# A change to a kernel

A Trainium2 kernel in raw Bass. Each change is traced through the code before it is run; then its result is given, and at the end why.

## The inputs

The reference program's inputs, by name, type and shape:

~~~text
x: float32 [8, 112, 512]
ctx_1024: float32 [8, 375, 256]
L0_attn_wq: float32 [512, 512]
L0_attn_wk: float32 [512, 512]
L0_attn_wv: float32 [512, 512]
L0_attn_wo: float32 [512, 512]
L0_xattn_Wq: float32 [512, 2048]
L0_xattn_Wk: float32 [256, 2048]
L0_xattn_Wv: float32 [256, 2048]
L0_xattn_Wo: float32 [2048, 512]
L0_xattn_gq: float32 [128]
L0_xattn_gk: float32 [128]
L0_ffn_gate_w: float32 [8, 512]
L0_ffn_gate_bias: float32 [8]
L0_ffn_shared_gw: float32 [1408, 512]
L0_ffn_shared_dw: float32 [512, 704]
L0_ffn_up_w: float32 [8, 704, 512]
L0_ffn_down_w: float32 [8, 512, 352]
~~~

## The kernel

This version passes the check below. Parts that the changes do not touch are left out, as marked.

~~~python
from contextlib import ExitStack
import concourse.bass as bass
from concourse import mybir
F32 = mybir.dt.float32
F32R = mybir.dt.float32r
U32 = mybir.dt.uint32
ALU = mybir.AluOpType
ACT = mybir.ActivationFunctionType
AX_X = mybir.AxisListType.X
P = 128
BANK = 512
B, T, D = 8, 112, 512
TOK = B * T
DC = D // P
HALF = B // 2
HT = HALF * T
# ... lines 17 to 19 left out
SA_HEADS, SA_DH, WINDOW = 16, 32, 64
QUAD = P // SA_DH
QUADS = SA_HEADS // QUAD
SA_SCALE = float(SA_DH) ** -0.5
XA_HEADS, XA_DH = 16, 128
KV, CD = 375, 256
CC = CD // P
KT_N = 3
KT = KV // KT_N
KVP = KV + 1
PAIRS = XA_HEADS // 2
PW = 2 * XA_DH
# ... lines 32 to 37 left out
def hold(eng, sem, i, per, n):
    if isinstance(i, int) and i * per + n <= 0:
        return
    eng.wait_ge(sem, i * per + n)
# ... lines 42 to 54 left out
def three_products(pe, out, st_hi, st_lo, mv_hi, mv_lo, first, last):
    pe.matmul(out, st_hi, mv_hi, start=first, stop=False)
    pe.matmul(out, st_lo, mv_hi, start=False, stop=False)
    return pe.matmul(out, st_hi, mv_lo, start=False, stop=last)
def layer_norm_stages(nc, env, sem):
    resid, st, mv, rstd, half = env["resid"], env["ln_stats"], env["ln_mv"], env["ln_rstd"], env["neg_half"]
# ... lines 61 to 76 left out
def turn_stages(nc, env, sem, bank):
    resid, hi, lo, ident = env["resid"], env["xT_hi"], env["xT_lo"], env["ident"]
    view = bank[:, 0:DC * T].rearrange("p (c t) -> p c t", c=DC)
    def turn(pe, b):
# ... lines 81 to 83 left out
        for c in range(DC):
            mm = pe.transpose(bank[:, c * T:(c + 1) * T], resid[0:T, b, c * P:(c + 1) * P], ident[0:T, 0:T])
# ... lines 86 to 96 left out
def self_attention(nc, env, xT, x, ctxT, wvT, w_quads):
    LAG, HEAD = 4, 5
    N = QUADS * B
    resid, xT_hi, xT_lo, ident = env["resid"], env["xT_hi"], env["xT_lo"], env["ident"]
    ctx_hi, ctx_lo = env["ctx_hi"], env["ctx_lo"]
    with ExitStack() as es:
# ... lines 103 to 108 left out
        wv_raw = sb("wv_raw", [P, DC, D])
        wv_hi, wv_lo = sb("wv_hi", [P, DC, D], F32R), sb("wv_lo", [P, DC, D], F32R)
        w_raw = sb("w_raw", [P, 3, D])
        w_hi, w_lo = sb("w_hi", [P, 3, D], F32R), sb("w_lo", [P, 3, D], F32R)
        V = sb("V", [P, B, D])
# ... lines 114 to 116 left out
        probs = sb("probs", [P, 4, QUAD, T])
        probsT = sb("probsT", [P, 2, QUAD * T])
        o_nat = sb("o_nat", [P, 2, P])
        oT_hi, oT_lo = sb("oT_hi", [P, 2, T], F32R), sb("oT_lo", [P, 2, T], F32R)
        row_max, neg_max = sb("row_max", [P, 4, QUAD]), sb("neg_max", [P, 4, QUAD])
        row_sum, inv_sum = sb("row_sum", [P, 4, QUAD]), sb("inv_sum", [P, 4, QUAD])
        scores_ps = ps("scores_ps", [P, QUAD, BANK])
        probsT_ps = ps("probsT_ps", [P, BANK])
        o_ps = ps("o_ps", [P, BANK])
        y_ps = ps("y_ps", [P, BANK])
# ... lines 127 to 131 left out
        sem = {n: es.enter_context(nc.semaphore("sa_" + n)) for n in names}
# ... lines 133 to 139 left out
            hold(pool, sem["y_ready"], i, B, B * q)
# ... lines 141 to 147 left out
        def _(sp):
# ... lines 149 to 155 left out
            sp.dma_start(ctx_raw[:], ctxT[:, :, B // 2 * KV:B * KV]).then_inc(sem["ctx_loaded"], 16)
            with sp.Fori(1, QUADS) as q:
                sp.wait_ge(sem["qk_lo_done"], q)
                sp.dma_start(w_raw[:, 0:2, :], w_quads[q, :, 0:2, :]).then_inc(sem["qk_loaded"], 16)
                sp.wait_ge(sem["wo_lo_done"], q)
                sp.dma_start(w_raw[:, 2, :], w_quads[q, :, 2, :]).then_inc(sem["wo_loaded"], 16)
        @block.gpsimd
        def _(pool):
# ... lines 164 to 174 left out
            pool.tensor_copy(wv_hi[:], wv_raw[:]).then_inc(sem["wv_hi_done"], 1)
            split_qk_hi(pool, 0, 0)
            split_wo_hi(pool, 0, 0)
            for half in range(2):
# ... lines 179 to 182 left out
                pool.tensor_tensor(ctx_lo[:, :, cols], ctx_raw[:], ctx_hi[:, :, cols].bitcast(F32),
                                   ALU.subtract).then_inc(sem["ctx_lo_done"], 1)
# ... lines 185 to 191 left out
        def _(act):
            act.wait_ge(sem["xT_loaded"], 16)
            for c in range(DC):
                act.copy(xT_hi[:, c, :], xT_raw[:, c, :]).then_inc(sem["xT_hi_done"], 1)
            for b in range(B):
                act.wait_ge(sem["v_ready"], b + 1)
                act.copy(V[0:T, b, :], scores_ps[0:T, b % QUAD, :]).then_inc(sem["v_copied"], 1)
            def proj_out(i, p):
# ... lines 200 to 202 left out
                act.copy(dst[:, g * HT:(g + 1) * HT], proj_ps[:, 0:HT]).then_inc(sem["proj_copied"], 1)
            proj_out(0, 0)
            proj_out(0, 1)
            def slot(s, i):
                u = s - 4
                if u >= 0:
                    hold(act, sem["oT_ready"], i, B, u + 1)
                    hold(act, sem["y_ready"], i, B, u - 1)
                    act.copy(oT_hi[:, u % 2, :], o_ps[:, 0:T]).then_inc(sem["oT_hi_done"], 1)
                u = s - 2
                if 0 <= u < N:
                    hold(act, sem["probsT_ready"], i, B, u + 1)
                    hold(act, sem["o_ready"], i, B, u - 1)
                    act.copy(probsT[0:T, u % 2, :], probsT_ps[0:T, 0:QUAD * T]).then_inc(sem["probsT_copied"], 1)
# ... lines 217 to 220 left out
                if u < N:
                    hold(act, sem["negmax_ready"], i, B, u + 1)
                    hold(act, sem["probsT_ready"], i, B, u - 3)
                    for r in range(QUAD):
                        act.activation(probs[0:T, u % 4, r, :], masked[0:T, u % 2, r, :], ACT.Exp,
                                       bias=neg_max[0:T, u % 4, r:r + 1], scale=SA_SCALE,
                                       accum_out=row_sum[0:T, u % 4, r:r + 1]).then_inc(sem["exp_done"], 1)
            run_slots(act, slot, HEAD, LAG, QUADS)
        @block.vector
        def _(dve):
            dve.wait_ge(sem["wv_hi_done"], 1)
            dve.tensor_tensor(wv_lo[:], wv_raw[:], wv_hi[:].bitcast(F32), ALU.subtract).then_inc(sem["wv_lo_done"], 1)
            for c in range(DC):
                dve.wait_ge(sem["xT_hi_done"], c + 1)
                dve.tensor_tensor(xT_lo[:, c, :], xT_raw[:, c, :], xT_hi[:, c, :].bitcast(F32),
                                  ALU.subtract).then_inc(sem["xT_lo_done"], 1)
            def split_qk_lo(i, q):
                hold(dve, sem["qk_hi_done"], i, 1, q + 1)
                dve.tensor_tensor(w_lo[:, 0:2, :], w_raw[:, 0:2, :], w_hi[:, 0:2, :].bitcast(F32),
                                  ALU.subtract).then_inc(sem["qk_lo_done"], 1)
            def split_wo_lo(i, q):
                hold(dve, sem["wo_hi_done"], i, 1, q + 1)
                dve.tensor_tensor(w_lo[:, 2, :], w_raw[:, 2, :], w_hi[:, 2, :].bitcast(F32),
                                  ALU.subtract).then_inc(sem["wo_lo_done"], 1)
# ... lines 245 to 248 left out
            def slot(s, i):
                u = s - 4
                if u >= 0:
                    hold(dve, sem["oT_hi_done"], i, B, u + 1)
                    dve.tensor_tensor(oT_lo[:, u % 2, :], o_ps[:, 0:T], oT_hi[:, u % 2, :].bitcast(F32),
                                      ALU.subtract).then_inc(sem["oT_lo_done"], 1)
# ... lines 255 to 257 left out
                if u < N:
                    hold(dve, sem["scores_ready"], i, B, u + 1)
                    hold(dve, sem["exp_done"], i, QUAD * B, QUAD * (u - 1))
                    dve.tensor_tensor(masked[0:T, u % 2], scores_ps[0:T, :, 0:T], mask[0:T],
                                      ALU.add).then_inc(sem["masked_done"], 1)
                    hold(dve, sem["masked_done"], i, B, u + 1)
                    dve.tensor_reduce(row_max[0:T, u % 4, :], masked[0:T, u % 2], AX_X, ALU.max).then_inc(sem["max_ready"], 1)
                    hold(dve, sem["max_ready"], i, B, u + 1)
                    dve.tensor_scalar(neg_max[0:T, u % 4, :], row_max[0:T, u % 4, :], -SA_SCALE, None,
                                      ALU.mult).then_inc(sem["negmax_ready"], 1)
# ... lines 268 to 270 left out
                if 0 <= u < N:
                    hold(dve, sem["exp_done"], i, QUAD * B, QUAD * (u + 1))
                    dve.reciprocal(inv_sum[0:T, u % 4, :], row_sum[0:T, u % 4, :]).then_inc(sem["inv_ready"], 1)
                u = s - 3
                if 0 <= u < N:
                    hold(dve, sem["o_ready"], i, B, u + 1)
                    hold(dve, sem["inv_ready"], i, B, u + 1)
                    hold(dve, sem["oT_ready"], i, B, u - 1)
                    dve.tensor_tensor(o_nat[0:T, u % 2, :].rearrange("p (h d) -> p h d", h=QUAD),
                                      o_ps[0:T, 0:P].rearrange("p (h d) -> p h d", h=QUAD),
                                      inv_sum[0:T, u % 4, :].unsqueeze(2).broadcast_to([T, QUAD, SA_DH]),
                                      ALU.mult).then_inc(sem["o_scaled"], 1)
                u = s - 4
                if u >= 0:
                    hold(dve, sem["y_ready"], i, B, u + 1)
                    hold(dve, sem["y_added"], i, B, u)
                    dve.tensor_tensor(resid[0:T, u % B, :], resid[0:T, u % B, :], y_ps[0:T, :],
                                      ALU.add).then_inc(sem["y_added"], 1)
            run_slots(dve, slot, HEAD, LAG, QUADS)
        @block.tensor
        def _(pe):
            pe.wait_ge(sem["wv_lo_done"], 1)
            pe.wait_ge(sem["xT_lo_done"], DC)
            for b in range(B):
                if b >= QUAD:
                    pe.wait_ge(sem["v_copied"], b - QUAD + 1)
                cols = slice(b * T, (b + 1) * T)
                for c in range(DC):
                    mm = three_products(pe, scores_ps[0:T, b % QUAD, :], xT_hi[:, c, cols], xT_lo[:, c, cols],
                                        wv_hi[:, c, :], wv_lo[:, c, :], c == 0, c == DC - 1)
                mm.then_inc(sem["v_ready"], 1)
            def project(i, p):
                hold(pe, sem["qk_lo_done"], i, 1, p // 4 + 1)
                hold(pe, sem["proj_copied"], i, 4, p)
                g = p // 2 % 2
                for c in range(DC):
                    w = slice(c * P, (c + 1) * P)
                    mm = three_products(pe, proj_ps[:, 0:HT], w_hi[:, p % 2, w], w_lo[:, p % 2, w],
                                        xT_hi[:, c, g * HT:(g + 1) * HT], xT_lo[:, c, g * HT:(g + 1) * HT],
                                        c == 0, c == DC - 1)
                mm.then_inc(sem["proj_ready"], 1)
            project(0, 0)
            project(0, 1)
            pe.wait_ge(sem["v_copied"], B)
            pe.wait_ge(sem["consts_set"], 7)
            def slot(s, i):
# ... lines 317 to 321 left out
                if u < N:
                    hold(pe, sem["proj_copied"], i, 4, 4 * (u // B) + 2 * (u % B // HALF) + 2)
                    hold(pe, sem["masked_done"], i, B, u)
                    cols = slice(u % B * T, (u % B + 1) * T)
                    for r in range(QUAD):
                        rows = slice(r * SA_DH, (r + 1) * SA_DH)
                        mm = pe.matmul(scores_ps[0:T, r, 0:T], qT[rows, cols], kT[rows, cols], start=True, stop=True)
                    mm.then_inc(sem["scores_ready"], 1)
                u = s - 2
                if 0 <= u < N:
                    hold(pe, sem["exp_done"], i, QUAD * B, QUAD * (u + 1))
                    hold(pe, sem["probsT_copied"], i, B, u)
                    for r in range(QUAD):
                        mm = pe.transpose(probsT_ps[0:T, r * T:(r + 1) * T], probs[0:T, u % 4, r, :], ident[0:T, 0:T])
                    mm.then_inc(sem["probsT_ready"], 1)
                p = proj_in(s)
                if p is not None:
                    project(i, p)
                u = s - 3
                if 0 <= u < N:
                    hold(pe, sem["probsT_copied"], i, B, u + 1)
                    hold(pe, sem["oT_lo_done"], i, B, u)
                    for r in range(QUAD):
                        head = (i + u // B) * P + r * SA_DH
                        mm = pe.matmul(o_ps[0:T, r * SA_DH:(r + 1) * SA_DH], probsT[0:T, u % 2, r * T:(r + 1) * T],
                                       V[0:T, u % B, bass.ds(head, SA_DH)], start=True, stop=True)
                    mm.then_inc(sem["o_ready"], 1)
                u = s - 4
                if u >= 0:
                    hold(pe, sem["wo_lo_done"], i, 1, u // B + 1)
                    hold(pe, sem["oT_lo_done"], i, B, u + 1)
                    hold(pe, sem["y_added"], i, B, u)
                    three_products(pe, y_ps[0:T, :], oT_hi[:, u % 2, :], oT_lo[:, u % 2, :], w_hi[:, 2, :], w_lo[:, 2, :],
                                   True, True).then_inc(sem["y_ready"], 1)
            run_slots(pe, slot, HEAD, LAG, QUADS)
def cross_attention(nc, env, w_pairs, gains):
    LAG, HEAD = 3, 3
    N = PAIRS * B
    resid, xT_hi, xT_lo, ident = env["resid"], env["xT_hi"], env["xT_lo"], env["ident"]
    ctx_hi, ctx_lo = env["ctx_hi"], env["ctx_lo"]
    with ExitStack() as es:
# ... lines 363 to 366 left out
        wq_raw, wk_raw, wv_raw, wo_raw = (sb("wq_raw", [P, DC, PW]), sb("wk_raw", [P, CC, PW]),
                                          sb("wv_raw", [P, CC, PW]), sb("wo_raw", [P, 2, D]))
        wq_hi, wq_lo = sb("wq_hi", [P, DC, PW], F32R), sb("wq_lo", [P, DC, PW], F32R)
        wk_hi, wk_lo = sb("wk_hi", [P, CC, PW], F32R), sb("wk_lo", [P, CC, PW], F32R)
        wv_hi, wv_lo = sb("wv_hi", [P, CC, PW], F32R), sb("wv_lo", [P, CC, PW], F32R)
        wo_hi, wo_lo = sb("wo_hi", [P, 2, D], F32R), sb("wo_lo", [P, 2, D], F32R)
# ... lines 373 to 375 left out
        q_ms, q_scale = sb("q_ms", [P, 2, 2, HALF]), sb("q_scale", [P, 2, 2, HALF])
        k_sq, k_hat = sb("k_sq", [P, KT_N * PW]), sb("k_hat", [P, KT_N * PW])
        k_ss, k_ms, k_inv = sb("k_ss", [P, 2 * KT_N]), sb("k_ms", [P, 2 * KT_N]), sb("k_inv", [P, 2 * KT_N])
        sum_eps = sb("sum_eps", [P, 2 * KT_N])
        kT_hi, kT_lo = sb("kT_hi", [P, 2, KVP], F32R), sb("kT_lo", [P, 2, KVP], F32R)
        V = sb("V", [P, 4, KT_N * PW])
        probs = sb("probs", [P, 2, 2, KV])
        probsT = sb("probsT", [P, 2, 2, KT_N * T])
        oT_hi, oT_lo = sb("oT_hi", [P, 2, 2, T], F32R), sb("oT_lo", [P, 2, 2, T], F32R)
        row_max, bias = sb("row_max", [P, 2, 2]), sb("bias", [P, 2, 2])
        row_sum, inv_sum = sb("row_sum", [P, 2, 2]), sb("inv_sum", [P, 2, 2])
        k01_ps = ps("k01_ps", [P, BANK])
        kv2_ps = ps("kv2_ps", [P, BANK])
        v01_ps = ps("v01_ps", [P, BANK])
        turn_ps = ps("turn_ps", [P, 2, BANK])
        scores_ps = ps("scores_ps", [P, 2, BANK])
        y_ps = ps("y_ps", [P, BANK])
        names = """wq_loaded wk_loaded wv_loaded wo_loaded gains_loaded gain_ready pads_set
            wq_hi_done wq_lo_done wk_hi_done wk_lo_done wv_hi_done wv_lo_done wo_hi_done wo_lo_done
            q_ready q_hi_done q_sq_done q_lo_done qss_ready qms_done q_scale_done
            k_ready k_sq_done kss_done kms_done kinv_done khat_done v_ready v_copied
            kT_ready kT_hi_done kT_lo_done scores_ready max_done bias_ready exp_done inv_done probs_done
            probsT_ready probsT_0_done probsT_1_done o_ready oT_hi_done oT_lo_done y_ready y_added""".split()
        sem = {n: es.enter_context(nc.semaphore("xa_" + n)) for n in names + LN_SEMS + TURN_SEMS}
        ln_stats, ln_power, ln_apply = layer_norm_stages(nc, env, sem)
        turn, turn_high, turn_low = turn_stages(nc, env, sem, y_ps)
        block = es.enter_context(nc.Block())
        def split_hi(pool, i, q, name, raw, hi, done, per, count):
            hold(pool, sem[name + "_loaded"], i, 16, 16 * (q + 1))
            hold(pool, sem[done], i, per, count)
            round_high(pool, hi[:], raw[:], env["zero"]).then_inc(sem[name + "_hi_done"], 1)
        def split_lo(dve, i, q, name, raw, hi, lo):
            hold(dve, sem[name + "_hi_done"], i, 1, q + 1)
            dve.tensor_tensor(lo[:], raw[:], hi[:].bitcast(F32), ALU.subtract).then_inc(sem[name + "_lo_done"], 1)
        def proj_after(s):
            p = {1: 2, 2: 3, 5: 4, 6: 5}.get(s % B)
            if p is None or 4 * (s // B) + p >= 4 * PAIRS:
                return None
            return 4 * (s // B) + p
        def squares_after(s):
            k = {3: 1, 7: 2}.get(s % B)
            if k is None or 2 * (s // B) + k >= 2 * PAIRS:
# ... lines 418 to 420 left out
        def _(sp):
            loads = ((wk_raw, "wk", slice(4 * PW, 6 * PW)), (wv_raw, "wv", slice(6 * PW, 8 * PW)),
                     (wq_raw, "wq", slice(0, 4 * PW)), (wo_raw, "wo", slice(8 * PW, 12 * PW)))
            for raw, name, cols in loads:
                sp.dma_start(raw[:].rearrange("p a n -> p (a n)"), w_pairs[0, :, cols]).then_inc(sem[name + "_loaded"], 16)
                if name == "wq":
                    sp.dma_start(gain_in[:], gains).then_inc(sem["gains_loaded"], 16)
            with sp.Fori(1, PAIRS) as q:
# ... lines 429 to 432 left out
        @block.gpsimd
        def _(pool):
            pool.memset(kT_hi[:, :, KV:KVP].bitcast(F32), 0.0).then_inc(sem["pads_set"], 1)
            pool.memset(kT_lo[:, :, KV:KVP].bitcast(F32), 0.0).then_inc(sem["pads_set"], 1)
            pool.memset(sum_eps[:], XA_DH * RMS_EPS).then_inc(sem["pads_set"], 1)
            split_hi(pool, 0, 0, "wk", wk_raw, wk_hi, "k_ready", B, 0)
            split_hi(pool, 0, 0, "wv", wv_raw, wv_hi, "v_ready", 2 * B, 0)
            split_hi(pool, 0, 0, "wq", wq_raw, wq_hi, "q_ready", 4, 0)
            pool.wait_ge(sem["gains_loaded"], 16)
            pool.tensor_scalar(gain[:], gain_in[:, 0:1], gain_in[:, 1:2], XA_SCALE * XA_DH, ALU.mult,
                               ALU.mult).then_inc(sem["gain_ready"], 1)
            ln_power(pool)
            def query_scale(i, k):
                g = k % 2
                hold(pool, sem["qms_done"], i, 2, k + 1)
                hold(pool, sem["exp_done"], i, 2 * B, B * (k - 1))
                pool.tensor_tensor(q_scale[0:T, g], q_ms[0:T, g], env["neg_half"][0:T, 0:2 * HALF].rearrange(
                    "p (a b) -> p a b", a=2), ALU.pow).then_inc(sem["q_scale_done"], 1)
# ... lines 451 to 458 stand in the diff
                    pool.tensor_tensor(k_ms[0:KT, :], k_ss[0:KT, :], sum_eps[0:KT, :], ALU.add).then_inc(sem["kms_done"], 1)
                    hold(pool, sem["kms_done"], i, B, u + 1)
                    hold(pool, sem["khat_done"], i, 2 * B, 2 * u)
                    pool.tensor_tensor(k_inv[0:KT, :], k_ms[0:KT, :], env["neg_half"][0:KT, 0:2 * KT_N],
                                       ALU.pow).then_inc(sem["kinv_done"], 1)
                u = s - 1
                if 0 <= u < N:
                    hold(pool, sem["inv_done"], i, B, u + 1)
                    pool.tensor_tensor(probs[0:T, u % 2], probs[0:T, u % 2],
                                       inv_sum[0:T, u % 2, :].unsqueeze(2).broadcast_to([T, 2, KV]),
                                       ALU.mult).then_inc(sem["probs_done"], 1)
                if s % B == 3 and s // B + 1 < PAIRS:
                    q = s // B + 1
                    split_hi(pool, i, q, "wq", wq_raw, wq_hi, "q_ready", 4, 4 * q)
# ... lines 473 to 478 stand in the diff
                if s == 0:
                    query_scale(0, 0)
            run_slots(pool, slot, HEAD, LAG, PAIRS)
        @block.scalar
        def _(act):
            def queries_out(i, p):
                g, h = p // 2 % 2, p % 2
                hold(act, sem["q_ready"], i, 4, p + 1)
                act.activation(qT_hi[:, h, g * HT:(g + 1) * HT], y_ps[:, 0:HT], ACT.Copy,
                               scale=gain[:, 0:1]).then_inc(sem["q_hi_done"], 1)
                if h == 0:
# ... lines 490 to 499 stand in the diff
                    hold(act, sem["kss_done"], i, B, u)
# ... lines 501 to 506 stand in the diff
                    hold(act, sem["probsT_ready"], i, B, u - 1)
                    for h in range(2):
                        act.activation(probs[0:T, u % 2, h, :], scores_ps[0:T, h, 0:KV], ACT.Exp,
# ... lines 510 to 534 stand in the diff
                if s == 0:
                    for b in range(B):
                        turn_high(act, b)
                    act.wait_ge(sem["gain_ready"], 1)
                    queries_out(0, 0)
                    queries_out(0, 1)
            run_slots(act, slot, HEAD, LAG, PAIRS)
        @block.vector
        def _(dve):
            ln_stats(dve)
            split_lo(dve, 0, 0, "wk", wk_raw, wk_hi, wk_lo)
            split_lo(dve, 0, 0, "wv", wv_raw, wv_hi, wv_lo)
            ln_apply(dve)
            def queries_out(i, p):
                g, h = p // 2 % 2, p % 2
                cols = slice(g * HT, (g + 1) * HT)
                hold(dve, sem["q_sq_done"], i, 4, p + 1)
                dve.scalar_tensor_tensor(out=qT_lo[:, h, cols], in0=y_ps[:, 0:HT], scalar=gain[:, 0:1],
                                         in1=qT_hi[:, h, cols].bitcast(F32), op0=ALU.mult,
                                         op1=ALU.subtract).then_inc(sem["q_lo_done"], 1)
            def mean_squares(i, k):
                hold(dve, sem["qss_ready"], i, 2, k + 1)
                hold(dve, sem["q_scale_done"], i, 2, k - 1)
# ... lines 558 to 572 stand in the diff
                    hold(dve, sem["kms_done"], i, B, u)
                    dve.tensor_reduce(k_ss[0:KT, :], k_sq[0:KT, :].rearrange("p (a d) -> p a d", d=XA_DH), AX_X,
# ... lines 575 to 589 stand in the diff
                    hold(dve, sem["kT_ready"], i, B, u)
                    dve.tensor_tensor(k_hat[0:KT, 0:2 * PW].rearrange("p (a d) -> p a d", d=XA_DH),
                                      k01_ps[0:KT, :].rearrange("p (a d) -> p a d", d=XA_DH),
                                      k_inv[0:KT, 0:4].unsqueeze(2).broadcast_to([KT, 4, XA_DH]),
                                      ALU.mult).then_inc(sem["khat_done"], 1)
                    dve.tensor_tensor(k_hat[0:KT, 2 * PW:3 * PW].rearrange("p (a d) -> p a d", d=XA_DH),
# ... lines 596 to 626 stand in the diff
                k = squares_after(s)
                if k is not None:
                    mean_squares(i, k)
                if s == 0:
                    for b in range(B):
                        turn_low(dve, b)
                    split_lo(dve, 0, 0, "wq", wq_raw, wq_hi, wq_lo)
                    dve.wait_ge(sem["gain_ready"], 1)
                    queries_out(0, 0)
                    queries_out(0, 1)
                    mean_squares(0, 0)
            run_slots(dve, slot, HEAD, LAG, PAIRS)
        @block.tensor
        def _(pe):
            def project(out, u, tile, w_hi, w_lo):
                cols = slice(u % B * KV + tile * KT, u % B * KV + (tile + 1) * KT)
                for c in range(CC):
                    mm = three_products(pe, out, ctx_hi[:, c, cols], ctx_lo[:, c, cols], w_hi[:, c, :], w_lo[:, c, :],
                                        c == 0, c == CC - 1)
                return mm
            def queries(i, p):
                g, h = p // 2 % 2, p % 2
                hold(pe, sem["wq_lo_done"], i, 1, p // 4 + 1)
                hold(pe, sem["q_lo_done"], i, 4, p)
                for c in range(DC):
                    w = slice(h * XA_DH, (h + 1) * XA_DH)
                    mm = three_products(pe, y_ps[:, 0:HT], wq_hi[:, c, w], wq_lo[:, c, w],
                                        xT_hi[:, c, g * HT:(g + 1) * HT], xT_lo[:, c, g * HT:(g + 1) * HT],
                                        c == 0, c == DC - 1)
                mm.then_inc(sem["q_ready"], 1)
            def sum_squares(i, k):
                hold(pe, sem["q_sq_done"], i, 4, 2 * k + 2)
                hold(pe, sem["q_lo_done"], i, 4, 2 * k + 2)
                for h in range(2):
                    for b in range(HALF):
                        at = h * HALF + b
                        mm = pe.matmul(y_ps[0:T, at:at + 1], q_sq[:, h, b * T:(b + 1) * T], env["ones"][:, 0:1],
# ... lines 664 to 669 stand in the diff
                    hold(pe, sem["oT_lo_done"], i, B, u - 1)
                    for h in range(2):
                        for t in range(KT_N):
# ... lines 673 to 686 stand in the diff
                    hold(pe, sem["q_lo_done"], i, 4, 4 * (u // B) + 2 * (u % B // HALF) + 2)
                    hold(pe, sem["exp_done"], i, 2 * B, 2 * u)
                    cols = slice(u % B * T, (u % B + 1) * T)
                    for h in range(2):
                        mm = three_products(pe, scores_ps[0:T, h, 0:KVP], qT_hi[:, h, cols], qT_lo[:, h, cols],
                                            kT_hi[:, h, :], kT_lo[:, h, :], True, True)
                    mm.then_inc(sem["scores_ready"], 1)
                u = s - 2
                if 0 <= u < N:
                    hold(pe, sem["probs_done"], i, B, u + 1)
                    if s - 1 < N:
                        hold(pe, sem["kT_lo_done"], i, B, u + 2)
                    else:
                        hold(pe, sem["oT_lo_done"], i, B, u)
                    for h in range(2):
                        for t in range(KT_N):
                            mm = pe.transpose(turn_ps[0:KT, h, t * T:(t + 1) * T], probs[0:T, u % 2, h, t * KT:(t + 1) * KT],
                                              ident[0:T, 0:T])
# ... lines 705 to 737 stand in the diff
                    queries(i, p)
                if k is not None:
                    hold(pe, sem["y_added"], i, B, s - 2)
                    sum_squares(i, k)
                if s == 0:
                    for b in range(B):
                        turn(pe, b)
                    pe.wait_ge(sem["turn_lo"], B)
                    queries(0, 0)
                    queries(0, 1)
                    sum_squares(0, 0)
            def read_out(s, i):
                hold(pe, sem["y_added"], i, B, s - 3)
                p, k = proj_after(s - 1), squares_after(s - 1)
                if p is not None:
                    hold(pe, sem["q_lo_done"], i, 4, p + 1)
                if k is not None:
                    hold(pe, sem["qms_done"], i, 2, k + 1)
            pe.wait_ge(sem["pads_set"], 3)
            run_slots(pe, slot, HEAD, LAG, PAIRS)
def experts(nc, env, gateT, gate_bias, w_up, w_down, out):
    resid, xT_hi, xT_lo = env["resid"], env["xT_hi"], env["xT_lo"]
    E = EXPERTS
    with ExitStack() as es:
# ... lines 762 to 778 left out
        y_ps = ps("y_ps", [P, 2, BANK])
        turn_ps = ps("turn_ps", [P, BANK])
        logit_ps = ps("logit_ps", [P, BANK])
        names = """gate_loaded up_loaded down_loaded iota_set logits_ready logits_exp router up_hi_done up_lo_done down_hi_done
            down_lo_done up_ready silu_done mul_done h_hi_done h_lo_done y_ready share_set y_added out_ln out_mean out_pow
            out_done stored""".split()
        sem = {n: es.enter_context(nc.semaphore("ex_" + n)) for n in names + LN_SEMS + TURN_SEMS}
# ... lines 786 to 788 left out
        turn, turn_high, turn_low = turn_stages(nc, env, sem, turn_ps)
        block = es.enter_context(nc.Block())
        @block.sync
        def _(sp):
# ... lines 793 to 801 left out
            for b in range(B):
                sp.wait_ge(sem["out_done"], b + 1)
                sp.dma_start(out[b], resid[0:T, b, :]).then_inc(sem["stored"], 16)
            sp.wait_ge(sem["stored"], 16 * B)
        @block.gpsimd
        def _(pool):
# ... lines 808 to 810 left out
            with pool.Fori(0, UNITS_E) as e:
                pool.wait_ge(sem["up_hi_done"], e + 1)
                pool.tensor_tensor(up_lo[:], up_raw[:], up_hi[:].bitcast(F32), ALU.subtract).then_inc(sem["up_lo_done"], 1)
                pool.wait_ge(sem["down_loaded"], e * 32 + 32)
                pool.wait_ge(sem["y_ready"], e * B)
                round_high(pool, down_hi[:, 0:2, :], down_raw[:, 0:2, :], env["zero"]).then_inc(sem["down_hi_done"], 1)
                round_high(pool, down_hi[0:HID - 2 * P, 2, :], down_raw[0:HID - 2 * P, 2, :], env["zero"]).then_inc(sem["down_hi_done"], 1)
                for j in range(UPS):
# ... lines 819 to 824 left out
                    pool.tensor_tensor(h_lo[0:m, c, cols], h_full[0:m, j % 2, :], h_hi[0:m, c, cols].bitcast(F32),
                                       ALU.subtract).then_inc(sem["h_lo_done"], 1)
                pool.wait_ge(sem["y_ready"], e * B + HALF)
            out_power(pool)
        @block.scalar
        def _(act):
# ... lines 831 to 835 left out
            with act.Fori(0, UNITS_E) as e:
                act.wait_ge(sem["up_loaded"], e * 16 + 16)
                act.wait_ge(sem["up_ready"], e * UPS)
                act.copy(up_hi[:], up_raw[:]).then_inc(sem["up_hi_done"], 1)
# ... lines 840 to 848 left out
        def _(dve):
# ... lines 850 to 859 left out
            step(dve.tensor_scalar(score[0:T], score[0:T], 1.0, None, ALU.add))
            step(dve.reciprocal(score[0:T], score[0:T]))
            dve.wait_ge(sem["gate_loaded"], 32)
            step(dve.tensor_tensor(chosen[0:T], score[0:T], gate_b[0:T, :].unsqueeze(1).broadcast_to([T, B, E]), ALU.add))
# ... lines 864 to 868 left out
            for k in range(2):
                step(dve.tensor_tensor(onehot[0:T, k], iota_e[0:T], top_f[0:T, :, k:k + 1].broadcast_to([T, B, E]),
                                       ALU.is_equal))
            step(dve.tensor_tensor(onehot[0:T, 0], onehot[0:T, 0], onehot[0:T, 1], ALU.add))
            step(dve.tensor_tensor(onehot[0:T, 0], onehot[0:T, 0], score[0:T], ALU.mult))
            step(dve.tensor_reduce(total[0:T, 0, :], onehot[0:T, 0], AX_X, ALU.add))
            step(dve.reciprocal(total[0:T, 1, :], total[0:T, 0, :]))
            step(dve.memset(share[0:T, :, E:UNITS_E], 1.0))
            step(dve.tensor_tensor(share[0:T, :, 0:E], onehot[0:T, 0],
                                   total[0:T, 1, :].unsqueeze(2).broadcast_to([T, B, E]), ALU.mult))
            with dve.Fori(0, UNITS_E) as e:
                dve.wait_ge(sem["down_hi_done"], e * 2 + 2)
                dve.tensor_tensor(down_lo[:, 0:2, :], down_raw[:, 0:2, :], down_hi[:, 0:2, :].bitcast(F32), ALU.subtract)
                dve.tensor_tensor(down_lo[0:HID - 2 * P, 2, :], down_raw[0:HID - 2 * P, 2, :],
                                  down_hi[0:HID - 2 * P, 2, :].bitcast(F32), ALU.subtract).then_inc(sem["down_lo_done"], 1)
                dve.wait_ge(sem["y_added"], e * B)
                dve.tensor_copy(share_e[0:T, :], share[0:T, :, bass.ds(e, 1)].rearrange("p b o -> p (b o)")).then_inc(sem["share_set"], 1)
                for j in range(UPS):
# ... lines 887 to 892 left out
                    dve.tensor_tensor(h_full[0:m, j % 2, :], silu_g[0:m, j % 2, :], gu_ps[0:m, j % 2, 1, 0:HT],
                                      ALU.mult).then_inc(sem["mul_done"], 1)
                dve.wait_ge(sem["share_set"], e + 1)
                for b in range(B):
                    dve.wait_ge(sem["y_ready"], e * B + b + 1)
                    dve.wait_ge(sem["y_added"], e * B + b)
                    dve.scalar_tensor_tensor(out=resid[0:T, b, :], in0=y_ps[0:T, b % 2, :], scalar=share_e[0:T, b:b + 1],
                                             in1=resid[0:T, b, :], op0=ALU.mult, op1=ALU.add).then_inc(sem["y_added"], 1)
            dve.wait_ge(sem["y_added"], UNITS_E * B)
# ... lines 902 to 904 left out
        def _(pe):
# ... lines 906 to 909 left out
            for b in range(B):
                cols = slice(b * T, (b + 1) * T)
                for c in range(DC):
                    for part in (xT_hi, xT_lo):
                        mm = pe.matmul(logit_ps[0:T, b * E:(b + 1) * E], part[:, c, cols].bitcast(F32), gate_w[:, c, :],
                                       start=(c == 0 and part is xT_hi), stop=(c == DC - 1 and part is xT_lo))
            mm.then_inc(sem["logits_ready"], 1)
            with pe.Fori(0, UNITS_E) as e:
                pe.wait_ge(sem["up_lo_done"], e + 1)
                for j in range(UPS):
# ... lines 920 to 926 left out
                    for half in range(2):
                        w = slice(half * HID + at, half * HID + at + m)
                        for d in range(DC):
                            mm = three_products(pe, gu_ps[0:m, j % 2, half, 0:HT], up_hi[:, d, w], up_lo[:, d, w],
                                                xT_hi[:, d, cols], xT_lo[:, d, cols], d == 0, d == DC - 1)
                    mm.then_inc(sem["up_ready"], 1)
                pe.wait_ge(sem["down_lo_done"], e + 1)
                for b in range(B):
                    if b == 0:
                        pe.wait_ge(sem["h_lo_done"], e * UPS + HC)
                    if b == HALF:
                        pe.wait_ge(sem["h_lo_done"], e * UPS + UPS)
                    if b < 2:
                        pe.wait_ge(sem["y_added"], e * B)
                    else:
                        pe.wait_ge(sem["y_added"], e * B + b - 1)
                    cols = slice(b * T, (b + 1) * T)
                    for c, (_, m) in enumerate(HID_TILES):
                        mm = three_products(pe, y_ps[0:T, b % 2, :], h_hi[0:m, c, cols], h_lo[0:m, c, cols],
                                            down_hi[0:m, c, :], down_lo[0:m, c, :], c == 0, c == HC - 1)
                    mm.then_inc(sem["y_ready"], 1)
def decoder_layer(nc, xT, x, ctxT, wvT, w_quads, w_pairs, gains, gateT, gate_bias, w_up, w_down, out):
    with ExitStack() as es:
        def sb(name, shape, dt=F32):
            return es.enter_context(nc.sbuf_tensor(name, shape, dt))
        env = {
            "resid": sb("resid", [P, B, D]),
# ... lines 954 to 963 left out
        with ExitStack() as ctx_es:
            for name in ("ctx_hi", "ctx_lo"):
                env[name] = ctx_es.enter_context(nc.sbuf_tensor(name, [P, CC, B * KV], F32R))
# ... lines 967 to 1021 left out
~~~

## The check

Each version is built for the chip and then run in the instruction-level simulator with its race detector on. The run must end, and the outputs must be finite and agree with the reference within bounds. A version can fail by a data race, a semaphore race, a deadlock, NaN or inf, wrong values, a read of memory that it has not written, or a refusal by the build. The simulator fills memory that was never written with NaN and refuses most reads of bytes that still belong to an earlier tile.

## Change 1, to the kernel above

~~~diff
--- before.py
+++ after.py
@@ -451,8 +451,6 @@
             def slot(s, i):
                 if s % B == 0 and 1 <= s // B < PAIRS:
                     split_hi(pool, i, s // B, "wv", wv_raw, wv_hi, "v_ready", 2 * B, 2 * B * (s // B))
-                if s % B == 3:
-                    split_hi(pool, i, s // B, "wo", wo_raw, wo_hi, "y_ready", B, B * (s // B))
                 u = s
                 if u < N:
                     hold(pool, sem["kss_done"], i, B, u + 1)
@@ -473,6 +471,8 @@
                 if s % B == 7 and s // B + 1 < PAIRS:
                     q = s // B + 1
                     split_hi(pool, i, q, "wk", wk_raw, wk_hi, "k_ready", 2 * B, 2 * B * q)
+                if s % B == 2 and s // B < PAIRS:
+                    split_hi(pool, i, s // B, "wo", wo_raw, wo_hi, "y_ready", B, B * (s // B))
                 k = squares_after(s)
                 if k is not None:
                     query_scale(i, k)
@@ -490,10 +490,6 @@
                     hold(act, sem["qss_ready"], i, 2, p // 2)
                 act.activation(q_sq[:, h, :], y_ps[:, 0:HT], ACT.Square).then_inc(sem["q_sq_done"], 1)
             def slot(s, i):
-                u = s - 1
-                if 0 <= u < N:
-                    hold(act, sem["kT_ready"], i, B, u + 1)
-                    act.copy(kT_hi[:, :, 0:KV], turn_ps[:, :, 0:KV]).then_inc(sem["kT_hi_done"], 1)
                 u = s
                 if u < N:
                     hold(act, sem["k_ready"], i, 2 * B, 2 * u + 1)
@@ -501,6 +497,20 @@
                     act.activation(k_sq[0:KT, 0:2 * PW], k01_ps[0:KT, :], ACT.Square).then_inc(sem["k_sq_done"], 1)
                     hold(act, sem["k_ready"], i, 2 * B, 2 * u + 2)
                     act.activation(k_sq[0:KT, 2 * PW:3 * PW], kv2_ps[0:KT, 0:PW], ACT.Square).then_inc(sem["k_sq_done"], 1)
+                u = s - 1
+                if 0 <= u < N:
+                    hold(act, sem["kT_ready"], i, B, u + 1)
+                    act.copy(kT_hi[:, :, 0:KV], turn_ps[:, :, 0:KV]).then_inc(sem["kT_hi_done"], 1)
+                u = s
+                if u < N:
+                    hold(act, sem["v_ready"], i, 2 * B, 2 * u + 1)
+                    hold(act, sem["o_ready"], i, B, u - 3)
+                    act.copy(V[0:KT, u % 4, 0:2 * PW], v01_ps[0:KT, :]).then_inc(sem["v_copied"], 1)
+                u = s - 2
+                if 0 <= u < N:
+                    hold(act, sem["probsT_ready"], i, B, u + 1)
+                    hold(act, sem["o_ready"], i, B, u - 1)
+                    act.copy(probsT[0:KT, u % 2, 0, :], turn_ps[0:KT, 0, 0:KT_N * T]).then_inc(sem["probsT_0_done"], 1)
                 u = s - 1
                 if 0 <= u < N:
                     hold(act, sem["bias_ready"], i, B, u + 1)
@@ -510,25 +520,15 @@
                                        bias=bias[0:T, u % 2, h:h + 1],
                                        scale=q_scale[0:T, u % B // HALF, h, u % HALF:u % HALF + 1],
                                        accum_out=row_sum[0:T, u % 2, h:h + 1]).then_inc(sem["exp_done"], 1)
-                u = s - 2
-                if 0 <= u < N:
-                    hold(act, sem["probsT_ready"], i, B, u + 1)
-                    hold(act, sem["o_ready"], i, B, u - 1)
-                    act.copy(probsT[0:KT, u % 2, 0, :], turn_ps[0:KT, 0, 0:KT_N * T]).then_inc(sem["probsT_0_done"], 1)
-                u = s
-                if u < N:
-                    hold(act, sem["v_ready"], i, 2 * B, 2 * u + 1)
-                    hold(act, sem["o_ready"], i, B, u - 3)
-                    act.copy(V[0:KT, u % 4, 0:2 * PW], v01_ps[0:KT, :]).then_inc(sem["v_copied"], 1)
+                u = s
+                if u < N:
+                    hold(act, sem["v_ready"], i, 2 * B, 2 * u + 2)
+                    act.copy(V[0:KT, u % 4, 2 * PW:3 * PW], kv2_ps[0:KT, PW:2 * PW]).then_inc(sem["v_copied"], 1)
                 u = s - 2
                 if 0 <= u < N:
                     hold(act, sem["o_ready"], i, B, u + 1)
                     hold(act, sem["y_ready"], i, B, u - 1)
                     act.copy(oT_hi[:, u % 2], turn_ps[:, :, 0:T]).then_inc(sem["oT_hi_done"], 1)
-                u = s
-                if u < N:
-                    hold(act, sem["v_ready"], i, 2 * B, 2 * u + 2)
-                    act.copy(V[0:KT, u % 4, 2 * PW:3 * PW], kv2_ps[0:KT, PW:2 * PW]).then_inc(sem["v_copied"], 1)
                 p = proj_after(s)
                 if p is not None:
                     queries_out(i, p)
@@ -558,15 +558,6 @@
                 dve.tensor_scalar(q_ms[0:T, k % 2].rearrange("p a b -> p (a b)"), y_ps[0:T, 0:2 * HALF], XA_DH * RMS_EPS,
                                   None, ALU.add).then_inc(sem["qms_done"], 1)
             def slot(s, i):
-                if s % B == 0 and 1 <= s // B < PAIRS:
-                    split_lo(dve, i, s // B, "wv", wv_raw, wv_hi, wv_lo)
-                if s % B == 3:
-                    split_lo(dve, i, s // B, "wo", wo_raw, wo_hi, wo_lo)
-                u = s - 1
-                if 0 <= u < N:
-                    hold(dve, sem["kT_hi_done"], i, B, u + 1)
-                    dve.tensor_tensor(kT_lo[:, :, 0:KV], turn_ps[:, :, 0:KV], kT_hi[:, :, 0:KV].bitcast(F32),
-                                      ALU.subtract).then_inc(sem["kT_lo_done"], 1)
                 u = s
                 if u < N:
                     hold(dve, sem["k_sq_done"], i, 2 * B, 2 * u + 2)
@@ -575,15 +566,17 @@
                                       ALU.add).then_inc(sem["kss_done"], 1)
                 u = s - 1
                 if 0 <= u < N:
-                    hold(dve, sem["scores_ready"], i, B, u + 1)
-                    hold(dve, sem["bias_ready"], i, B, u)
-                    dve.tensor_reduce(row_max[0:T, u % 2, :], scores_ps[0:T, :, 0:KV], AX_X, ALU.max).then_inc(sem["max_done"], 1)
-                    hold(dve, sem["max_done"], i, B, u + 1)
-                    hold(dve, sem["q_scale_done"], i, 2, 2 * (u // B) + u % B // HALF + 1)
-                    hold(dve, sem["exp_done"], i, 2 * B, 2 * (u - 1))
-                    dve.scalar_tensor_tensor(out=bias[0:T, u % 2, :], in0=row_max[0:T, u % 2, :], scalar=-1.0,
-                                             in1=q_scale[0:T, u % B // HALF, :, u % HALF], op0=ALU.mult,
-                                             op1=ALU.mult).then_inc(sem["bias_ready"], 1)
+                    hold(dve, sem["kT_hi_done"], i, B, u + 1)
+                    dve.tensor_tensor(kT_lo[:, :, 0:KV], turn_ps[:, :, 0:KV], kT_hi[:, :, 0:KV].bitcast(F32),
+                                      ALU.subtract).then_inc(sem["kT_lo_done"], 1)
+                if s % B == 0 and 1 <= s // B < PAIRS:
+                    split_lo(dve, i, s // B, "wv", wv_raw, wv_hi, wv_lo)
+                u = s - 3
+                if 0 <= u < N:
+                    hold(dve, sem["y_ready"], i, B, u + 1)
+                    hold(dve, sem["y_added"], i, B, u)
+                    dve.tensor_tensor(resid[0:T, u % B, :], resid[0:T, u % B, :], y_ps[0:T, :],
+                                      ALU.add).then_inc(sem["y_added"], 1)
                 u = s
                 if u < N:
                     hold(dve, sem["kinv_done"], i, B, u + 1)
@@ -596,31 +589,38 @@
                                       kv2_ps[0:KT, 0:PW].rearrange("p (a d) -> p a d", d=XA_DH),
                                       k_inv[0:KT, 4:6].unsqueeze(2).broadcast_to([KT, 2, XA_DH]),
                                       ALU.mult).then_inc(sem["khat_done"], 1)
+                u = s - 1
+                if 0 <= u < N:
+                    hold(dve, sem["scores_ready"], i, B, u + 1)
+                    hold(dve, sem["bias_ready"], i, B, u)
+                    dve.tensor_reduce(row_max[0:T, u % 2, :], scores_ps[0:T, :, 0:KV], AX_X, ALU.max).then_inc(sem["max_done"], 1)
+                    hold(dve, sem["max_done"], i, B, u + 1)
+                    hold(dve, sem["q_scale_done"], i, 2, 2 * (u // B) + u % B // HALF + 1)
+                    hold(dve, sem["exp_done"], i, 2 * B, 2 * (u - 1))
+                    dve.scalar_tensor_tensor(out=bias[0:T, u % 2, :], in0=row_max[0:T, u % 2, :], scalar=-1.0,
+                                             in1=q_scale[0:T, u % B // HALF, :, u % HALF], op0=ALU.mult,
+                                             op1=ALU.mult).then_inc(sem["bias_ready"], 1)
                 u = s - 2
                 if 0 <= u < N:
                     hold(dve, sem["probsT_ready"], i, B, u + 1)
                     hold(dve, sem["o_ready"], i, B, u - 1)
                     dve.tensor_copy(probsT[0:KT, u % 2, 1, :], turn_ps[0:KT, 1, 0:KT_N * T]).then_inc(sem["probsT_1_done"], 1)
+                if s % B == 3 and s // B + 1 < PAIRS:
+                    split_lo(dve, i, s // B + 1, "wq", wq_raw, wq_hi, wq_lo)
+                if s % B == 7 and s // B + 1 < PAIRS:
+                    split_lo(dve, i, s // B + 1, "wk", wk_raw, wk_hi, wk_lo)
                 u = s - 1
                 if 0 <= u < N:
                     hold(dve, sem["exp_done"], i, 2 * B, 2 * (u + 1))
                     hold(dve, sem["probs_done"], i, B, u - 1)
                     dve.reciprocal(inv_sum[0:T, u % 2, :], row_sum[0:T, u % 2, :]).then_inc(sem["inv_done"], 1)
-                if s % B == 3 and s // B + 1 < PAIRS:
-                    split_lo(dve, i, s // B + 1, "wq", wq_raw, wq_hi, wq_lo)
                 u = s - 2
                 if 0 <= u < N:
                     hold(dve, sem["oT_hi_done"], i, B, u + 1)
                     dve.tensor_tensor(oT_lo[:, u % 2], turn_ps[:, :, 0:T], oT_hi[:, u % 2].bitcast(F32),
                                       ALU.subtract).then_inc(sem["oT_lo_done"], 1)
-                u = s - 3
-                if 0 <= u < N:
-                    hold(dve, sem["y_ready"], i, B, u + 1)
-                    hold(dve, sem["y_added"], i, B, u)
-                    dve.tensor_tensor(resid[0:T, u % B, :], resid[0:T, u % B, :], y_ps[0:T, :],
-                                      ALU.add).then_inc(sem["y_added"], 1)
-                if s % B == 7 and s // B + 1 < PAIRS:
-                    split_lo(dve, i, s // B + 1, "wk", wk_raw, wk_hi, wk_lo)
+                if s % B == 2 and s // B < PAIRS:
+                    split_lo(dve, i, s // B, "wo", wo_raw, wo_hi, wo_lo)
                 p = proj_after(s)
                 if p is not None:
                     queries_out(i, p)
@@ -664,6 +664,14 @@
                                        start=True, stop=True)
                 mm.then_inc(sem["qss_ready"], 1)
             def slot(s, i):
+                u = s
+                if u < N:
+                    hold(pe, sem["wk_lo_done"], i, 1, u // B + 1)
+                    hold(pe, sem["khat_done"], i, 2 * B, 2 * u)
+                    project(k01_ps[0:KT, 0:PW], u, 0, wk_hi, wk_lo)
+                    project(k01_ps[0:KT, PW:2 * PW], u, 1, wk_hi, wk_lo).then_inc(sem["k_ready"], 1)
+                    hold(pe, sem["v_copied"], i, 2 * B, 2 * u)
+                    project(kv2_ps[0:KT, 0:PW], u, 2, wk_hi, wk_lo).then_inc(sem["k_ready"], 1)
                 u = s - 1
                 if 0 <= u < N:
                     hold(pe, sem["khat_done"], i, 2 * B, 2 * u + 2)
@@ -673,14 +681,20 @@
                             at = (2 * t + h) * XA_DH
                             mm = pe.transpose(turn_ps[:, h, t * KT:(t + 1) * KT], k_hat[0:KT, at:at + XA_DH], ident[0:KT, 0:KT])
                     mm.then_inc(sem["kT_ready"], 1)
-                u = s
-                if u < N:
-                    hold(pe, sem["wk_lo_done"], i, 1, u // B + 1)
-                    hold(pe, sem["khat_done"], i, 2 * B, 2 * u)
-                    project(k01_ps[0:KT, 0:PW], u, 0, wk_hi, wk_lo)
-                    project(k01_ps[0:KT, PW:2 * PW], u, 1, wk_hi, wk_lo).then_inc(sem["k_ready"], 1)
-                    hold(pe, sem["v_copied"], i, 2 * B, 2 * u)
-                    project(kv2_ps[0:KT, 0:PW], u, 2, wk_hi, wk_lo).then_inc(sem["k_ready"], 1)
+                u = s - 3
+                if 0 <= u < N:
+                    hold(pe, sem["wo_lo_done"], i, 1, u // B + 1)
+                    hold(pe, sem["oT_lo_done"], i, B, u + 1)
+                    read_out(s, i)
+                    for h in range(2):
+                        mm = three_products(pe, y_ps[0:T, :], oT_hi[:, u % 2, h, :], oT_lo[:, u % 2, h, :], wo_hi[:, h, :],
+                                            wo_lo[:, h, :], h == 0, h == 1)
+                    mm.then_inc(sem["y_ready"], 1)
+                u = s
+                if u < N:
+                    hold(pe, sem["wv_lo_done"], i, 1, u // B + 1)
+                    project(v01_ps[0:KT, 0:PW], u, 0, wv_hi, wv_lo)
+                    project(v01_ps[0:KT, PW:2 * PW], u, 1, wv_hi, wv_lo).then_inc(sem["v_ready"], 1)
                 u = s - 1
                 if 0 <= u < N:
                     hold(pe, sem["kT_lo_done"], i, B, u + 1)
@@ -705,33 +719,18 @@
                     mm.then_inc(sem["probsT_ready"], 1)
                 u = s
                 if u < N:
-                    hold(pe, sem["wv_lo_done"], i, 1, u // B + 1)
-                    project(v01_ps[0:KT, 0:PW], u, 0, wv_hi, wv_lo)
-                    project(v01_ps[0:KT, PW:2 * PW], u, 1, wv_hi, wv_lo).then_inc(sem["v_ready"], 1)
+                    hold(pe, sem["khat_done"], i, 2 * B, 2 * u + 2)
+                    project(kv2_ps[0:KT, PW:2 * PW], u, 2, wv_hi, wv_lo).then_inc(sem["v_ready"], 1)
                 u = s - 2
                 if 0 <= u < N:
-                    hold(pe, sem["probsT_0_done"], i, B, u + 1)
-                    hold(pe, sem["probsT_1_done"], i, B, u + 1)
                     hold(pe, sem["v_copied"], i, 2 * B, 2 * u + 2)
                     for h in range(2):
+                        hold(pe, sem[f"probsT_{h}_done"], i, B, u + 1)
                         for t in range(KT_N):
                             at = (2 * t + h) * XA_DH
                             mm = pe.matmul(turn_ps[:, h, 0:T], V[0:KT, u % 4, at:at + XA_DH],
                                            probsT[0:KT, u % 2, h, t * T:(t + 1) * T], start=(t == 0), stop=(t == KT_N - 1))
                     mm.then_inc(sem["o_ready"], 1)
-                u = s - 3
-                if 0 <= u < N:
-                    hold(pe, sem["wo_lo_done"], i, 1, u // B + 1)
-                    hold(pe, sem["oT_lo_done"], i, B, u + 1)
-                    read_out(s, i)
-                    for h in range(2):
-                        mm = three_products(pe, y_ps[0:T, :], oT_hi[:, u % 2, h, :], oT_lo[:, u % 2, h, :], wo_hi[:, h, :],
-                                            wo_lo[:, h, :], h == 0, h == 1)
-                    mm.then_inc(sem["y_ready"], 1)
-                u = s
-                if u < N:
-                    hold(pe, sem["khat_done"], i, 2 * B, 2 * u + 2)
-                    project(kv2_ps[0:KT, PW:2 * PW], u, 2, wv_hi, wv_lo).then_inc(sem["v_ready"], 1)
                 p, k = proj_after(s), squares_after(s)
                 if p is not None:
                     hold(pe, sem["y_added"], i, B, s - 2)
~~~

### Trace

1. Hunks in order.
- Pool: the "wo" high split moves from the front of slots with s % 8 == 3 to the end of slots with s % 8 == 2 (`wo_hi`, `wo_loaded`, `y_ready`).
- ACT: within a slot the order becomes squares(s), kT_hi(s-1), V01 copy(s), probsT_0(s-2), exp(s-1), V2 copy(s), oT_hi(s-2). It touches `turn_ps`, `k01_ps`, `kv2_ps`, `v01_ps`, `V`.
- DVE: the order becomes kss(s), kT_lo(s-1), wv split, y add(s-3), khat(s), max/bias(s-1), probsT_1(s-2), wq and wk splits, reciprocal(s-1), oT_lo(s-2), wo split, queries.
- PE: the order becomes K(s), kT(s-1), y(s-3), V01(s), scores(s-1), probsT(s-2), V2(s), o(s-2), queries. The `probsT_{h}_done` waits become per head.

2. Pool wo. Slot 2 gives q = 0 and waits `y_ready` >= 0. Slot 10 gives q = 1 and waits `y_ready` >= 8. Unit 7's y is issued in PE slot 10, third block, and needs `oT_lo_done` >= 8 from DVE slot 9. Slot 66 has s // B = 8 and is skipped. The DVE low split waits `wo_hi_done`, which follows that `y_ready`, so overwriting `wo_lo` after its last reader is ordered.

3. ACT and PSUM. Does the h = 0 product of o hit a bank still being read? At unit u, `probsT_0_done` >= u+1 means ACT has left `turn_ps` bank 0. DVE may still read bank 1, but h = 1 waits `probsT_1_done`. The PSUM page of the Trainium skill places collisions per bank and quadrant, so these two accesses sit apart. V2 into `kv2_ps` waits `khat_done` >= 2u+2. That follows kinv, kms, kss and both squares, so all readers of the K half are done. K of the next unit waits `v_copied` >= 2u.

4. `turn_ps` reuse. kT at unit s-1 waits `oT_lo_done` >= s-2, which covers unit s-3, whose o was in slot s-1. The probsT transposes wait `kT_lo_done` >= u+2 = s. Both reuses are covered.

5. `y_ps`. At slot 3, `read_out` asks `y_added` >= 0 and `q_lo_done` >= 4, where p = 3 came from slot 2. `sum_squares` with k = 1 at the end of slot 3 waits `y_added` >= 1. Slot 4 asks `qms_done` >= 2 before unit 1's y. These reads close before each rewrite.

6. Slots 0 to 2 for progress. Slot 1: DVE needs kT_hi(0), ACT needs kT(0), PE needs khat(0), all available. scores(0) leads to bias(0), exp(0), reciprocal(0) and `inv_done` = 1, then Pool scales the probs. Slot 2 behaves likewise: `inv_done` = 2 and `probs_done` = 2, with the wo split after both. No split of wq or wk falls in slots 1 and 2.

7. Slot 3, the first with the moved wq split. On DVE the block `split_lo(dve, i, s // B + 1, "wq", ...)` now stands above `dve.reciprocal(inv_sum...)`. With i = 0 and q = 1 it runs `hold(dve, sem["wq_hi_done"], i, 1, q + 1)`, which asks for `wq_hi_done` >= 2. The count is 1, from the single split before the slots. Who supplies the second?

8. Only Pool's `split_hi(pool, i, q, "wq", wq_raw, wq_hi, "q_ready", 4, 4 * q)` does, under s % B == 3. In Pool's slot it stands after the u = s-1 block, which the diff leaves alone. With u = 2 that block begins `hold(pool, sem["inv_done"], i, B, u + 1)`, asking for `inv_done` >= 3.

9. `inv_done` is raised only by the DVE reciprocal, once per unit: slot 1 gives 1, slot 2 gives 2, slot 3 would give 3. That third one is queued behind the DVE wait of step 7. DVE waits for Pool's wq split, Pool waits for the DVE reciprocal, and neither queue can pass its wait. Could another producer or a pre-credit break it? `wq_hi_done` has just the initial split and this one, and the `hold` shortcut skips only non-positive integer targets.

10. The same crossing exists at s % B == 7. The DVE wk split precedes the reciprocal while Pool's wk split follows its `inv_done` wait; it is never reached. The wo split is safe because DVE does it after the reciprocal. The wv split is safe because Pool does it at slot start, needing only V2 of the previous slot.

11. Lines of `run_slots` are left out, but any run of slot 3 with these two bodies meets the cycle. The other engines drain up to their next dependence: ACT finishes exp(2), and PE stops in slot 4 at the probsT transposes of unit 2 if not earlier. No race was found in the printed lines before that point, and the cycle holds on every schedule. The forecast is a deadlock between DVE and Pool in slot 3 of cross attention.

Verdict before the run: it deadlocks (chance of passing: 3 in 100).

### Result

The version deadlocked.

~~~text
DeadlockException: Deadlock detected!
simulate(): machine quiescent with 20 timeline(s) still parked — deadlock:
  Core 0: DVE waits for PL, PL waits for DVE.
  The program has branches, so an instruction said to be still to come may never run.
  Core 0: DVE is stuck at I-2547 (TensorTensor, kernel.py:409): xa_wq_hi
~~~

## Trying a fix

Steps 7 to 9 found this fault: the message's DVE and PL (Pool) waiting for each other, with DVE stuck at the TensorTensor on xa_wq_hi, are its cycle of `wq_hi_done` against `inv_done`. The wk crossing of step 10 needs the same mend.

~~~diff
--- before.py
+++ after.py
@@ -606,13 +606,13 @@
                     hold(dve, sem["o_ready"], i, B, u - 1)
                     dve.tensor_copy(probsT[0:KT, u % 2, 1, :], turn_ps[0:KT, 1, 0:KT_N * T]).then_inc(sem["probsT_1_done"], 1)
+                u = s - 1
+                if 0 <= u < N:
+                    hold(dve, sem["exp_done"], i, 2 * B, 2 * (u + 1))
+                    hold(dve, sem["probs_done"], i, B, u - 1)
+                    dve.reciprocal(inv_sum[0:T, u % 2, :], row_sum[0:T, u % 2, :]).then_inc(sem["inv_done"], 1)
                 if s % B == 3 and s // B + 1 < PAIRS:
                     split_lo(dve, i, s // B + 1, "wq", wq_raw, wq_hi, wq_lo)
                 if s % B == 7 and s // B + 1 < PAIRS:
                     split_lo(dve, i, s // B + 1, "wk", wk_raw, wk_hi, wk_lo)
-                u = s - 1
-                if 0 <= u < N:
-                    hold(dve, sem["exp_done"], i, 2 * B, 2 * (u + 1))
-                    hold(dve, sem["probs_done"], i, B, u - 1)
-                    dve.reciprocal(inv_sum[0:T, u % 2, :], row_sum[0:T, u % 2, :]).then_inc(sem["inv_done"], 1)
                 u = s - 2
                 if 0 <= u < N:
~~~

The reciprocal now raises `inv_done` before DVE waits for either high split, so Pool can scale the probs and reach its wq and wk splits. The low splits still end in slots 3 and 7, before `queries` in slot 5 and K in slot 8 need them. No count or buffer changes. The remaining risk is a race or deadlock in the rest of the reordering that the first stop hid; the printed waits appear to cover each reuse. Chance of passing: 90 in 100.

The patched version passed the check.

The run confirms that the DVE and Pool cycle is gone and that nothing behind it fails the check; the patched version was not run on a chip. The patch cures the fault. It gives up the early place of the wq and wk low splits, ahead of the reciprocal. Moving Pool's two high splits above its `inv_done` wait is another place to mend. No run tested the wk move alone.

## Why change 1 failed

Each engine's queue is in order, so a wait may not stand ahead of the increment that its producer needs first. The rule follows from the in-order streams and the counts of the semaphores. Before the change, the wq low split stood behind `dve.reciprocal(inv_sum...)` and the wk one stood after the y add, later still in the slot. A chip would hang too; the Trainium skill's page on debugging hangs lists unsatisfiable waits as a cause.

The trace in hindsight. Steps 7 to 9 decided it, and their counts recount correctly. One aside is false. Step 10 says the Pool wv split is "needing only V2 of the previous slot"; `split_hi` also holds for `wv_loaded` >= 16 * (q + 1). Step 3 says that K of the next unit waits `v_copied` >= 2u; that count holds with u as the unit of that K, and with u as the unit of the V2 before it, as in the rest of the step, it is 2u+2. Step 11 places PE's stop at "the probsT transposes of unit 2 if not earlier". It is earlier: kT(3) in slot 4 asks `oT_lo_done` >= 2, and the count is 1, since unit 1's subtraction follows DVE's blocked split. Step 10's second crossing, wk at s % B == 7, is absent from the patched version, where DVE's low split follows the reciprocal. Step 11 relied on the left-out `run_slots`; the message settles that the cycle is reached.

To carry over. When blocks are reordered within one engine's slot, take each wait that now stands ahead of an increment it used to follow, find its producer on the other engine, and check that the producer is not held, directly or through the waits of further engines, by one that needs that increment. Run this at the first slot where each conditional block, such as `s % B == 3`, fires.
